# A change to a kernel

A Trainium2 kernel in Tile for eight cores. Each change is traced through the code before it is run; then its result is given, and at the end why.

## The inputs

From the reference program:

~~~python
kernel_name = 'mk_decoder_postln_d1_seqx_r8_f8d048'
~~~

The reference program's inputs, by name, type and shape, before any split over the cores:

~~~text
x: bfloat16 [32, 56, 128]
ctx_1024: bfloat16 [32, 1500, 128]
L0_attn_Wq: bfloat16 [128, 128]
L0_attn_Wk: bfloat16 [128, 128]
L0_attn_Wv: bfloat16 [128, 128]
L0_attn_Wo: bfloat16 [128, 128]
L0_attn_Ww1: bfloat16 [128, 8]
L0_attn_Ww2: bfloat16 [8, 128]
L0_attn_Wb: bfloat16 [128, 16]
L0_attn_Wf: bfloat16 [128, 16]
L0_attn_delta: bfloat16 [16]
L0_xattn_Wq: bfloat16 [128, 128]
L0_xattn_bq: bfloat16 [128]
L0_xattn_Wk: bfloat16 [128, 128]
L0_xattn_bk: bfloat16 [128]
L0_xattn_Wv: bfloat16 [128, 128]
L0_xattn_bv: bfloat16 [128]
L0_ffn_ln1_g: bfloat16 [128]
L0_ffn_ln1_b: bfloat16 [128]
L0_ffn_w_qkv: bfloat16 [128, 384]
L0_ffn_b_qkv: bfloat16 [384]
L0_ffn_w_o: bfloat16 [128, 128]
L0_ffn_b_o: bfloat16 [128]
L0_ffn_ln2_g: bfloat16 [128]
L0_ffn_ln2_b: bfloat16 [128]
L0_ffn_gate_w: bfloat16 [128, 8]
L0_ffn_gate_b: bfloat16 [8]
L0_ffn_W1: bfloat16 [8, 128, 512]
L0_ffn_b1: bfloat16 [8, 512]
L0_ffn_W2: bfloat16 [8, 512, 128]
L0_ffn_b2: bfloat16 [8, 128]
~~~

## The kernel

This version passes the check below. Parts that the changes do not touch are left out, as marked.

~~~python
import contextlib
import numpy as np
import ml_dtypes
from concourse import mybir
BF = mybir.dt.bfloat16
F32 = mybir.dt.float32
AF = mybir.ActivationFunctionType
ALU = mybir.AluOpType
AX = mybir.AxisListType
NB = 4
S = 56
D = 128
H = 16
HD = 8
NK = 1500
KC = 12
E = 8
DFF = 512
BIG = -30000.0
SCALE_HD = HD ** -0.5
EPS = 1e-5
def input_shard_spec():
    c8 = ("core_a", "core_b", "hbm")
    return {"x": (c8, None, None), "ctx_1024": (c8, None, None)}
# ... lines 25 to 37 left out
    bd = (head[:, None] == head[None, :]).astype(float)
# ... lines 39 to 59 left out
    for pp in range(2):
# ... lines 61 to 75 left out
def kernel(tc, ins, outs):
    nc = tc.nc
    out = outs[0]
    V, A, G, T = nc.vector, nc.scalar, nc.gpsimd, nc.tensor
    tabs = _consts()
    with contextlib.ExitStack() as st:
        sb = st.enter_context(tc.sbuf_pool(name="sb", bufs=1))
        ps = st.enter_context(tc.psum_pool(name="ps", bufs=7))
        pw_ = st.enter_context(tc.psum_pool(name="pw", bufs=1))
        def bank(shape, dt=F32, name="bk"):
            return ps.tile(shape, dt, name=name, tag="bank")
        def sbt(shape, dt, name):
            return sb.tile(shape, dt, name=name)
        A.preload_act_table_set("natural_log_exp_and_others")
        def load(shape, name, src, eng=nc.sync, dt=BF):
            t = sbt(shape, dt, name)
            eng.dma_start(out=t[:], in_=src)
            return t
        def row(key, n=None, lo=0):
            v = ins[key][:] if n is None else ins[key][lo:lo + n]
            return v.rearrange("(o h) -> o h", o=1)
        def col(key, lo=0, n=128):
            return ins[key][lo:lo + n].rearrange("(d o) -> d o", o=1)
# ... lines 99 to 103 left out
        Ww1 = load([128, 8], "Ww1", ins["L0_attn_Ww1"][:, :])
        Ww2 = load([8, 128], "Ww2", ins["L0_attn_Ww2"][:, :])
        Wb = load([128, 16], "Wb", ins["L0_attn_Wb"][:, :])
        Wk = load([128, 128], "Wk", ins["L0_attn_Wk"][:, :])
        Wq = load([128, 128], "Wq", ins["L0_attn_Wq"][:, :])
        Wf = load([128, 16], "Wf", ins["L0_attn_Wf"][:, :])
        dl = load([1, 16], "dl", row("L0_attn_delta"))
# ... lines 111 to 117 left out
        for pp in range(2):
# ... lines 119 to 136 left out
        def C(k):
            for i in range(2):
                if k in tabs[i][1]:
                    o, n = tabs[i][1][k]
                    return ct[i][:, o:o + n]
        ident = C("ident")
        ones = sbt([1, 128], BF, "ones")
        V.memset(ones[:], 1.0)
        onesf = sbt([1, 128], F32, "onesf")
        V.memset(onesf[:], 1.0)
# ... lines 147 to 149 left out
        V.memset(epsq[:], EPS * EPS)
        eps6 = sbt([128, 1], F32, "eps6")
        V.memset(eps6[:], 1e-6)
        with tc.manual_schedule(engines={mybir.EngineType.Pool, mybir.EngineType.DVE, mybir.EngineType.PE}):
            prall = [sbt([128, 16, 2, 8, 8], BF, "prall%d" % p) for p in range(2)]
            QS = [sbt([128, 6 * 128 + 8], BF, "QS%d" % p) for p in range(2)]
            QSv = [q[:, 0:768].rearrange("p (k b i a) -> p k b i a", k=6, b=2, i=8) for q in QS]
            Vbd = [sbt([128, 2, 8, 2, 9], BF, "Vbd%d" % p) for p in range(2)]
            P1 = [sbt([128, H, 64], BF, "P1%d" % p) for p in range(2)]
            for p in range(2):
                G.memset(prall[p][:, 9:16], 0.0)
            for p in range(2):
                V.memset(QS[p][:], 0.0)
            WbE = sbt([128, H, HD], BF, "WbE")
            G.tensor_copy(WbE[:], Wb[:].unsqueeze(2).broadcast_to([128, H, HD]))
            for p in range(2):
                G.memset(Vbd[p][:], 0.0)
                for u in range(2):
                    G.memset(Vbd[p][64 * u:64 * u + 64, :, :, u, 8:9], 1.0)
            Stf = [sbt([128, 2560], BF, "St%d" % p) for p in range(2)]
            Stv = [t[:, 0:9 * 256].rearrange("p (u s b a) -> p u s b a", u=9, s=16, b=2) for t in Stf]
            for p in range(2):
                V.tensor_copy(Stv[p][:, 0, 0:8].rearrange("p s b a -> p s (b a)"), C("vinit").unsqueeze(2).broadcast_to([128, 8, 16]))
            pxT = bank([128, 2, 128], F32, "pxT")
            xT = sbt([128, NB, 64], BF, "xT")
            for pp in range(2):
                T.matmul(pxT[:, pp, :], xn[:, pp, :], C("perm")[0:112], start=True, stop=True)
            V.tensor_copy(xT[:, 0:2].rearrange("p b c -> p (b c)"), pxT[:, 0])
            A.copy(xT[:, 2:4].rearrange("p b c -> p (b c)"), pxT[:, 1])
            pw1 = bank([8, 128], F32, "pw1")
            T.matmul(pw1[:], Ww1[:], C("ident"), start=True, stop=True)
            w1T = sbt([8, 128], BF, "w1T")
            A.copy(w1T[:], pw1[:])
            pw12 = bank([128, 128], F32, "pw12")
            T.matmul(pw12[:], w1T[:], Ww2[:], start=True, stop=True)
            W12 = sbt([128, 128], BF, "W12")
            V.tensor_copy(W12[:], pw12[:])
            lsb = sbt([128, 2, H], BF, "lsb")
            Rf = sbt([128, 2, H, 64], BF, "Rf")
            Lst = [[None, None], [None, None]]
            def logit_bank(pp, hh):
                L = bank([128, 8, 64], F32, "L")
                Lf = L[:].rearrange("p h j -> p (h j)")
                T.matmul(Lf, ident, C("causal").unsqueeze(1).broadcast_to([128, 8, 64]), start=True, stop=False, skip_group_check=True)
                T.matmul(Lf, C("onesblk"), Rf[:, pp, 8 * hh:8 * hh + 8, :].rearrange("p h j -> p (h j)"), start=False, stop=False, skip_group_check=True)
                Lst[pp][hh] = L
            def values(pp):
                pv = bank([128, 2, 128], F32, "pv")
                for e in range(2):
                    for u in range(2):
                        T.matmul(pv[64 * u:64 * u + 64, e, :], xT[:, 2 * pp + e, :], Wv[:], start=True, stop=True)
                for u in range(2):
                    A.copy(Vbd[pp][64 * u:64 * u + 64, :, :, u, 0:8],
                           pv[64 * u:64 * u + 64].rearrange("p b (k u d) -> p b k u d", u=2, d=8)[:, :, :, u, :])
            ctxT = [sbt([128, KC * 125], BF, "ctxT%d" % b) for b in range(NB)]
            Wqk = sbt([128, 128], BF, "Wqk")
            bqk = sbt([128, 1], F32, "bqk")
# ... lines 207 to 219 left out
            def ctx_unit(b, g0):
                p = bank([128, 4, 128], BF, "pc")
                for c in range(4):
                    T.transpose(p[:, c, 0:125], ctx[b][:, g0 + c, :], ident[0:125, 0:125])
                A.copy(ctxT[b][:, g0 * 125:(g0 + 4) * 125].rearrange("p (c k) -> p c k", k=125), p[:, :, 0:125])
            units = [(b, 4 * g) for b in range(NB) for g in range(3)]
            def background():
# ... lines 227 to 231 left out
                T.matmul(pWqk[:, 128:129], xWk[:], xbq[:], start=True, stop=True)
                A.copy(Wqk[:], pWqk[:, 0:128])
                A.mul(bqk[:], pWqk[:, 128:129], D ** -0.5)
                pWv = bank([128, 128], BF, "pWv")
                T.transpose(pWv[:], xWv[:], ident)
                A.copy(WvT[:], pWv[:])
                ctx_unit(*units.pop(0))
                yield
# ... lines 240 to 243 left out
                for pp in range(2):
                    ctx_unit(*units.pop(0))
                    for hh in range(2):
                        logit_bank(pp, hh)
                    yield
            def late_prep():
                with tc.issue_after(pool_mark[-1].ins):
                    G.memset(brow[:], 0.0)
                    for k in range(2):
                        G.memset(Wp[k][:], 0.0)
                        src = wqkv[:, 128 * k:128 * k + 128].rearrange("p (g i d) -> p g i d", g=4, d=8)
                        if k == 0:
                            G.tensor_scalar(out=Wp[k][:, :, :, 0:8], in0=src, scalar1=SCALE_HD, scalar2=None, op0=ALU.mult)
                        else:
                            G.tensor_copy(Wp[k][:, :, :, 0:8], src)
                    G.tensor_scalar(out=brow[:, :, :, 0:8], in0=bqkv[:].rearrange("p (g i d) -> p g i d", g=4, d=8), scalar1=SCALE_HD, scalar2=None, op0=ALU.mult)
                    for p in range(2):
                        G.memset(Vb3[p][:], 0.0)
                        for u in range(2):
                            G.memset(Vb3[p][64 * u:64 * u + 64, :, :, :, u, 8:9], 1.0)
                        G.memset(P3[p][:], 0.0)
                    G.tensor_copy(lng[:], lnp[:])
                    G.tensor_copy(identf[:], ident)
                    G.tensor_copy(gwf[:], gw[:])
                    G.tensor_copy(gbf[:], gb[:].unsqueeze(1).broadcast_to([112, 2, 8]))
                    G.tensor_copy(b1f[:], b1[:])
                yield
            def bias_prep():
                pb = bank([128, 4], F32, "pb")
                for g in range(4):
                    T.matmul(pb[:, g:g + 1], brow[:, g].rearrange("p i d -> p (i d)"), ones[:, 0:1], start=True, stop=True)
                A.copy(bq4[:], pb[:])
                pbo = bank([1, 128], F32, "pbo")
                T.matmul(pbo[:], bvc[:], w_o[:], start=True, stop=False)
                T.matmul(pbo[:], ones[:, 0:1], b_o[:], start=False, stop=True)
                A.copy(bor[:], pbo[:])
                yield
                pbb = bank([128, 128], F32, "pbb")
                T.matmul(pbb[:], onesf[:], bor[:], start=True, stop=True)
                A.copy(borb[:], pbb[:])
                yield
            warm_bank = pw_.tile([128, 512], F32, name="warm", tag="warm")
            def warm(t, reps=4):
                T.matmul(warm_bank[:, 0:128 * reps], C("bd"), t.unsqueeze(1).broadcast_to([128, reps, 128]), start=True, stop=True)
            def flip(PT, Pt, half):
                pT = bank([128, 4, 128], BF, "pT")
                for k in range(4):
                    h0 = 8 * half + 2 * k
                    T.transpose(pT[:, k, :], Pt[:, h0:h0 + 2, :].rearrange("p h j -> p (h j)"), ident)
                V.tensor_copy(PT[:, 4 * half:4 * half + 4], pT[:])
            def pv(pO, PT, Vb, half):
                for k in range(4 * half, 4 * half + 4):
                    for e in range(2):
                        T.matmul(pO[64 * e:64 * e + 64, k, :], PT[:, k, 64 * e:64 * e + 64],
                                 Vb[:, e, k].rearrange("p u d -> p (u d)"), start=True, stop=True)
            def ln_tiles(nm):
                return sbt([128, 6], F32, nm + "s"), sbt([128, 2], F32, nm + "m"), sbt([128, 2], F32, nm + "r")
            def rstd(o, mv, double=False):
                if double:
                    A.activation(o, mv[:, 1:2], AF.Ln, bias=epsq[:], scale=1.0 + EPS)
                else:
                    A.activation(o, mv[:, 1:2], AF.Ln, bias=eps5[:])
                A.activation(o, o, AF.Exp, scale=-0.5)
            def ln_apply(dst, r, m, rs, eng=None):
                (eng or V).tensor_scalar(out=dst, in0=r, scalar1=m, scalar2=rs, op0=ALU.subtract, op1=ALU.mult)
            x2 = sbt([128, 2, 128], F32, "x2")
            x3 = sbt([128, 2, 128], F32, "x3")
            xhi = sbt([128, 2, 128], BF, "xhi")
            xlo = sbt([128, 2, 128], BF, "xlo")
            h2T = sbt([128, 2, 112], BF, "h2T")
            h2Tf = sbt([128, 2, 112], F32, "h2Tf")
            last_pool, pool_mark = [None], []
            def stream(pp):
                n_ = lambda s: "%s_%d" % (s, pp)
                xTp = xT[:, 2 * pp:2 * pp + 2].rearrange("p b c -> p (b c)")
                fl = lambda t: t[:].rearrange("p b i a -> p (b i a)")
                wT = sbt([128, 2, 8, 8], BF, n_("wT"))
                bw = sbt([128, 2, 8, 8], BF, n_("bw"))
                qT = sbt([128, 2, 8, 8], BF, n_("qT"))
                sq = sbt([128, 128], BF, n_("sq"))
                zc = sbt([128, 128], F32, n_("zc"))
                ez = sbt([128, 128], F32, n_("ez"))
                li = sbt([128, 128], F32, n_("li"))
                pz = bank([128, 144], F32, "pz")
                T.matmul(pz[:, 0:128], WbE[:].rearrange("p h d -> p (h d)"), xTp, start=True, stop=True)
                pw = bank([128, 128], F32, "pw")
                T.matmul(pw[:], W12[:], xTp, start=True, stop=True)
                V.tensor_scalar(out=zc[:], in0=pz[:, 0:128], scalar1=-30.0, scalar2=None, op0=ALU.max)
                A.activation(sq[:], pw[:], AF.Square)
                V.tensor_copy(fl(wT), pw[:])
                yield
                pss = bank([128, 128], F32, "pss")
                T.matmul(pss[:], C("bd"), sq[:], start=True, stop=True)
                A.activation(ez[:], zc[:], AF.Exp, scale=-1.0)
                A.activation(ez[:], ez[:], AF.Ln, bias=1.0)
                A.activation(li[:], pss[:], AF.Ln, bias=eps6[:])
                pr = [sbt([128, 16, 2, 8], BF, n_("pr%d" % i)) for i in range(2)]
                tt = [sbt([128, 16, 2, 8], BF, n_("tt%d" % i)) for i in range(2)]
                def project(i):
                    n = 8 + i
                    wi = wT[:, :, i, :].unsqueeze(1).broadcast_to([128, n, 2, 8])
                    V.tensor_tensor(out=pr[i % 2][:, 0:n], in0=Stv[pp][:, i, 0:n], in1=wi, op=ALU.mult)
                    pd = bank([128, 16, 2, 8], F32, "pd")
                    T.matmul(pd[:, 0:n].rearrange("p s b a -> p (s b a)"), C("bd"), pr[i % 2][:, 0:n].rearrange("p s b a -> p (s b a)"), start=True, stop=True)
                    return pd
                pd = project(0)
                yield
                V.tensor_tensor(out=li[:], in0=li[:], in1=ez[:], op=ALU.add)
                A.activation(li[:], li[:], AF.Exp, scale=-1.0)
                pkq = bank([128, 2, 128], F32, "pkq")
                T.matmul(pkq[:, 0], Wk[:], xTp, start=True, stop=True)
                T.matmul(pkq[:, 1], Wq[:], xTp, start=True, stop=True)
                T.matmul(pz[:, 128:144], xTp, Wf[:], start=True, stop=False)
                T.matmul(pz[:, 128:144], ones[:], dl[:], start=False, stop=True)
                yield
                V.scalar_tensor_tensor(out=fl(bw), in0=pw[:], scalar=2.0, in1=li[:], op0=ALU.mult, op1=ALU.mult)
                A.copy(Stf[pp][:, 384:384 + 8 * 272].rearrange("p (j x) -> p j x", x=272)[:, :, 0:16].rearrange("p j (b a) -> p j b a", b=2),
                       pkq[:, 0].rearrange("p (b j a) -> p j b a", b=2, j=8))
                A.mul(fl(qT), pkq[:, 1], SCALE_HD)
                zf = pz[:, 128:144]
                az = sbt([128, 16], F32, n_("az"))
                A.activation(az[:], zf, AF.Abs)
                A.activation(az[:], az[:], AF.Exp, scale=-1.0)
                A.activation(az[:], az[:], AF.Ln, bias=1.0)
                yield
                for i in range(8):
                    n = 8 + i
                    cur, nxt = Stv[pp][:, i], Stv[pp][:, i + 1]
                    bi = bw[:, :, i, :].unsqueeze(1).broadcast_to([128, n, 2, 8])
                    qi = qT[:, :, i, :].unsqueeze(1).broadcast_to([128, n + 1, 2, 8])
                    V.tensor_tensor(out=tt[i % 2][:, 0:n], in0=pd[:, 0:n], in1=bi, op=ALU.mult)
                    yield
                    V.tensor_tensor(out=nxt[:, 0:n], in0=cur[:, 0:n], in1=tt[i % 2][:, 0:n], op=ALU.subtract)
                    yield
                    if i < 7:
                        pd = project(i + 1)
                    yield
                    if i == 0:
                        V.scalar_tensor_tensor(out=lsb[:, pp], in0=zf, scalar=0.0, in1=az[:], op0=ALU.min, op1=ALU.subtract)
                        G.tensor_tensor(out=Rf[:, pp], in0=lsb[:, pp, :].unsqueeze(2).broadcast_to([128, H, 64]),
                                        in1=C("ntri").unsqueeze(1).broadcast_to([128, H, 64]), op=ALU.mult)
                    last_pool[0] = (V if i >= 4 else G).tensor_tensor(out=prall[pp][:, 0:n + 1, :, i, :], in0=nxt[:, 0:n + 1], in1=qi, op=ALU.mult)
                    if i == 3:
                        pool_mark.append(last_pool[0])
                    if pp == 1:
                        next(bg, None)
                    yield
                fin = Stv[pp][:, 8]
                Ls = Lst[pp]
                Pe = sbt([128, 2, 8, 8], BF, n_("Pe"))
                A.copy(Pe[:], fin[:, 0:8].rearrange("p e b a -> p b a e"))
                yield
                pqt = bank([128, 2, 8, 8], F32, "pqt")
                for e in range(8):
                    T.matmul(pqt[:].rearrange("p b i a -> p (b i a)"), C("sel%d" % e), prall[pp][:, e].rearrange("p b i a -> p (b i a)"), start=(e == 0), stop=(e == 7))
                A.copy(QS[pp][:, 1:1 + 129 * 6].rearrange("p (k x) -> p k x", x=129)[:, :, 0:128].rearrange("p k (m a) -> p k m a", a=8)[:, :, :, 0],
                       pqt[:].rearrange("p b i a -> p a (b i)")[:, 1:7])
                PBD = sbt([128, 2, 5, H, 8], BF, n_("PBD"))
                for e in range(2):
                    V.tensor_tensor(out=PBD[:, e], in0=Pe[:, e, 1:6, :].unsqueeze(2).broadcast_to([128, 5, H, 8]),
                                    in1=C("bd").rearrange("p (h e) -> p h e", e=8).unsqueeze(1).broadcast_to([128, 5, H, 8]), op=ALU.mult)
                yield
                Kx = sbt([128, 2, H, 8, 6], BF, n_("Kx"))
                for e in range(2):
                    V.tensor_tensor(out=Kx[:, e], in0=fin[:, 8:16, e, 0:6].unsqueeze(1).broadcast_to([128, H, 8, 6]),
                                    in1=C("hm48").rearrange("p (h j a) -> p h j a", j=8, a=6), op=ALU.mult)
                def cross(kb):
                    for hh in range(2):
                        L4 = Ls[hh][:].rearrange("p h (j a) -> p h j a", a=8)
                        for e in range(2):
                            T.matmul(L4[64 * e:64 * e + 64, :, :, kb], QSv[pp][:, kb, e].rearrange("p i a -> p (i a)"), Kx[:, e, 8 * hh:8 * hh + 8, :, kb], start=False, stop=False, skip_group_check=True)
                def diag(a):
                    for hh in range(2):
                        L4 = Ls[hh][:].rearrange("p h (j a) -> p h j a", a=8)
                        T.matmul(L4[:, :, :, a], C("diag%d" % a), Sa[:, 8 * hh:8 * hh + 8, :], start=False, stop=False, skip_group_check=True)
                psa = bank([128, 8, H], F32, "psa")
                Sa = sbt([128, H, 8], BF, n_("Sa"))
                for kb in range(4, -1, -1):
                    na = 5 - kb
                    pR = bank([128, 2, 8, na], F32, "pR")
                    for e in range(2):
                        T.matmul(pR[:, e], PBD[:, e, kb].rearrange("p h e -> p (h e)"), QSv[pp][:, kb + 1, e, :, kb + 2:7], start=True, stop=True)
                    A.copy(QSv[pp][:, kb, :, :, kb + 2:7], pR[:])
                    if kb == 4:
                        for j in range(8):
                            T.matmul(psa[:, j, :], prall[pp][:, 8 + j].rearrange("p b i a -> p (b i a)"), C("hm"), start=True, stop=True)
                        A.copy(Sa[:], psa[:].rearrange("p j h -> p h j"))
                    elif kb == 3:
                        for a in range(3):
# ... lines 433 to 448 left out
                for hh in range(2):
                    L = Ls[hh]
# ... lines 451 to 459 left out
                PT = sbt([128, 8, 128], BF, n_("aPT"))
# ... lines 461 to 519 left out
                for c in range(3):
                    L = bank([128, 512], F32, "L2")
                    for e in range(2):
                        T.matmul(L[64 * e:64 * e + 64, 0:500], qk[:, e * 64:e * 64 + 64], ctxT[2 * pp + e][:, c * 500:c * 500 + 500], start=True, stop=True)
                    V.tensor_reduce(out=m3[:, c:c + 1], in_=L[:, 0:500], axis=AX.X, op=ALU.max, negate=False)
                    banks.append(L)
                V.tensor_reduce(out=m3[:, 3:4], in_=m3[:, 0:3], axis=AX.X, op=ALU.max, negate=True)
                yield
                PT2 = sbt([125, KC, 128], BF, n_("PT2"))
                for c in range(3):
                    if c == 1 and pp == 1:
                        yield
                    A.activation(P2[:, c * 500:c * 500 + 500], banks[c][:, 0:500], AF.Exp, bias=m3[:, 3:4], accum_out=s3[:, c:c + 1])
                    p = bank([125, 4, 128], BF, "pp2")
                    for u in range(4):
                        k = 4 * c + u
                        T.transpose(p[:, u, :], P2[:, k * 125:(k + 1) * 125], ident)
                    V.tensor_copy(PT2[:, 4 * c:4 * c + 4, :], p[:])
                rs2 = sbt([128, 1], F32, n_("rs2"))
                V.tensor_reduce(out=s3[:, 3:4], in_=s3[:, 0:3], axis=AX.X, op=ALU.add)
                V.reciprocal(rs2[:], s3[:, 3:4])
                if pp == 0:
                    yield
                pA = bank([128, 128], F32, "pA")
                for e in range(2):
                    for c in range(KC):
                        T.matmul(pA[:, 64 * e:64 * e + 64], ctx[2 * pp + e][:, c, :], PT2[:, c, 64 * e:64 * e + 64], start=(c == 0), stop=(c == KC - 1))
                AT = sbt([128, 128], BF, n_("AT"))
                V.tensor_copy(AT[:], pA[:])
                yield
                po2 = bank([128, 128], F32, "po2")
                T.matmul(po2[:], AT[:], WvT[:], start=True, stop=True)
                warm(AT[:], 2)
                r2 = sbt([128, 128], F32, n_("r2"))
                V.scalar_tensor_tensor(out=r2[:], in0=po2[:], scalar=rs2[:], in1=x1v[:], op0=ALU.mult, op1=ALU.add)
                yield
                s6, mv, rs = ln_tiles(n_("l2"))
# ... lines 557 to 575 left out
                for g in range(4):
                    T.matmul(pa[:, g, :], Wp[0][:, g].rearrange("p i d -> p (i d)"), hT[:], start=True, stop=True)
                V.tensor_tensor(out=q4[:], in0=pa[:], in1=bq4[:].unsqueeze(2).broadcast_to([128, 4, 128]), op=ALU.add)
                for g in range(4):
                    T.matmul(pc[:, g, :], Wp[1][:, g].rearrange("p i d -> p (i d)"), hT[:], start=True, stop=True)
                A.copy(k4[:], pc[:])
                ln_apply(x2[:, pp], r2[:], mv[:, 0:1], rs[:, 0:1])
                x2b = sbt([128, 128], F32, n_("x2b"))
                G.tensor_tensor(out=x2b[:], in0=x2[:, pp], in1=borb[:], op=ALU.add)
                yield
                nm3 = sbt([128, 4, 4], BF, n_("nm3"))
                P3v = P3[pp][:].rearrange("p (i g) j -> p i g j", i=4)
                Lb = [bank([128, 4, 64], F32, "L3") for i in range(4)]
                for g in range(4):
                    for i in range(4):
                        r0 = 32 * i
                        for e in range(2):
                            T.matmul(Lb[i][64 * e:64 * e + 64, g, :], q4[r0:r0 + 32, g, e * 64:e * 64 + 64], k4[r0:r0 + 32, g, e * 64:e * 64 + 64],
                                     start=(g == 0), stop=False, skip_group_check=True, tile_position=(r0, 64 * e))
                for i in range(4):
                    V.tensor_reduce(out=nm3[:, i], in_=Lb[i][:, :, 0:S], axis=AX.X, op=ALU.max, negate=True)
                    T.matmul(Lb[i][:], ident, nm3[:, i].unsqueeze(2).broadcast_to([128, 4, 64]), start=False, stop=True, skip_group_check=True)
                    A.activation(P3v[:, i, :, 0:S], Lb[i][:, :, 0:S], AF.Exp)
                    if i == 1:
                        yield
                yield
                pv3 = bank([128, 2, 128], F32, "pv")
                for e in range(2):
                    for u in range(2):
                        T.matmul(pv3[64 * u:64 * u + 64, e, :], hT[:, e * 64:e * 64 + 64], wqkv[:, 256:384], start=True, stop=True)
                for e in range(2):
                    for u in range(2):
                        A.copy(Vb3[pp][64 * u:64 * u + 64, e, :, :, u, 0:8],
                               pv3[64 * u:64 * u + 64, e].rearrange("p (k u i d) -> p u i k d", u=2, i=4, d=8)[:, u])
                PT = sbt([128, 8, 128], BF, n_("bPT"))
# ... lines 611 to 615 left out
                for half in range(2):
                    pv(pO, PT, Vb3[pp][:].rearrange("p b i k u d -> p b (i k) u d"), half)
                warm(PT[:, 7], 2)
                pO6 = pO[:].rearrange("p k (u d) -> p (k u) d", d=9)
                rc3 = sbt([128, H], F32, n_("rc3"))
# ... lines 621 to 641 left out
                rstd(rs[:, 0:1], mv)
                warm(o3T[:])
                warm(o3T[:])
                yield
                h2 = sbt([128, 128], F32, n_("h2"))
                ln_apply(h2[:], x3[:, pp], mv[:, 0:1], rs[:, 0:1])
                yield
                ptf = bank([128, 2, 64], F32, "ptf")
                T.transpose(ptf[:].rearrange("p e s -> p (e s)"), h2[:], identf[:])
                A.activation(h2T[:, pp].rearrange("p (e s) -> p e s", e=2), ptf[:, :, 0:S], AF.Identity, scale=lng[:, 2:3], bias=lng[:, 3:4])
                V.tensor_scalar(out=h2Tf[:, pp].rearrange("p (e s) -> p e s", e=2), in0=ptf[:, :, 0:S], scalar1=lng[:, 2:3], scalar2=lng[:, 3:4], op0=ALU.mult, op1=ALU.add)
                x23 = sbt([128, 128], F32, n_("x23"))
                G.tensor_tensor(out=x23[:], in0=x2[:, pp], in1=x3[:, pp], op=ALU.add)
                G.tensor_copy(xhi[:, pp], x23[:])
                G.tensor_tensor(out=xlo[:, pp], in0=x23[:], in1=xhi[:, pp], op=ALU.subtract)
                yield
            bg = background()
            live = [stream(0), stream(1)]
            def advance(rounds):
                for _ in range(rounds):
                    for s in list(live):
                        if next(s, True):
                            live.remove(s)
            advance(36)
        for _ in late_prep():
            pass
        with tc.manual_schedule(engines={mybir.EngineType.PE, mybir.EngineType.DVE, mybir.EngineType.Activation}):
            advance(8)
            bp = bias_prep()
            while live:
                advance(1)
                next(bp, None)
        h2Tv = h2T[:].rearrange("p a c -> p (a c)")
        h2Tr = h2Tf[:].rearrange("p a (c r) -> p r (a c)", r=2)
        W1v = W1[:].rearrange("p e (f c) -> p e c f", c=4)
        hids = [sbt([128, 4, 224], BF, "hid%d" % e) for e in range(E)]
        m8 = sbt([112, 2, 8], F32, "m8")
        lg = sbt([112, 2, 8], F32, "lg")
        dg = sbt([112, 2, 8], F32, "dg")
        kg = sbt([112, 2, 8], F32, "kg")
        sg = sbt([112, 2], F32, "sg")
        ew = sbt([112, 2, 8], F32, "ew")
        ewb = sbt([112, 2, 8], BF, "ewb")
        ewT = sbt([8, 2, 112], BF, "ewT")
        acc = sbt([112, 2, 128], F32, "acc")
        def first_layer(e, n_dve):
            for c2 in range(2):
                ph = bank([128, 2, 224], F32, "ph")
                for u in range(2):
                    T.matmul(ph[:, u, :], W1v[:, e, 2 * c2 + u, :], h2Tv, start=True, stop=True)
                for u in range(2):
                    c = 2 * c2 + u
                    if c < 4 - n_dve:
                        A.activation(hids[e][:, c, :], ph[:, u, :], AF.Relu, bias=b1f[:, e, c:c + 1])
                    else:
                        V.tensor_scalar(out=hids[e][:, c, :], in0=ph[:, u, :], scalar1=b1f[:, e, c:c + 1], scalar2=0.0, op0=ALU.add, op1=ALU.max)
        def second_layer(e, prev):
            po = (pw_ if e % 2 else ps).tile([112, 2, 128], F32, name="po", tag="warm" if e % 2 else "bank")
            hv = hids[e][:].rearrange("f c (p r) -> f c r p", r=2)
            for r in range(2):
                for c in range(4):
                    T.matmul(po[:, r, :], hv[:, c, r], W2[:, e, c, :], start=(c == 0), stop=(c == 3))
            for r in range(2):
                V.scalar_tensor_tensor(out=acc[:, r, :], in0=po[:, r, :], scalar=ew[:, r, e:e + 1], in1=prev[:, r, :], op0=ALU.mult, op1=ALU.add)
        with tc.manual_schedule(engines={mybir.EngineType.PE, mybir.EngineType.DVE, mybir.EngineType.Activation}):
            first_layer(0, 0)
            pg = bank([112, 2, 8], F32, "pg")
            for r in range(2):
                T.matmul(pg[:, r, :], h2Tr[:, r], gwf[:], start=True, stop=True)
            V.tensor_tensor(out=lg[:], in0=pg[:], in1=gbf[:], op=ALU.add)
            for r in range(2):
                V.max(out=m8[:, r, :], in_=lg[:, r, :])
            V.tensor_tensor(out=dg[:], in0=lg[:], in1=m8[:, :, 0:1].broadcast_to([112, 2, 8]), op=ALU.subtract)
            V.tensor_tensor(out=kg[:], in0=lg[:], in1=m8[:, :, 1:2].broadcast_to([112, 2, 8]), op=ALU.is_ge)
            A.activation(dg[:], dg[:], AF.Exp)
            first_layer(1, 2)
            V.tensor_tensor(out=dg[:], in0=dg[:], in1=kg[:], op=ALU.mult)
            V.tensor_reduce(out=sg[:], in_=dg[:], axis=AX.X, op=ALU.add)
            V.reciprocal(sg[:], sg[:])
            V.tensor_tensor(out=ew[:], in0=dg[:], in1=sg[:].unsqueeze(2).broadcast_to([112, 2, 8]), op=ALU.mult)
            V.tensor_copy(ewb[:], ew[:])
            pb2 = bank([112, 2, 128], F32, "pb2")
            for r in range(2):
                for pp in range(2):
                    for k, xx in enumerate((xhi, xlo)):
                        T.matmul(pb2[:, r, :], C("pr%d%d" % (pp, r)), xx[:, pp], start=(pp == 0 and k == 0 and r == 0), stop=False, skip_group_check=True)
            first_layer(2, 2)
            pe_ = bank([8, 2, 128], BF, "pe")
            for r in range(2):
                T.transpose(pe_[:, r, 0:112], ewb[:, r, :], ident[0:112, 0:112])
            V.tensor_copy(ewT[:], pe_[:, :, 0:112])
            first_layer(3, 1)
            for r in range(2):
                T.matmul(pb2[:, r, :], ewT[:, r], b2[:], start=False, stop=True, skip_group_check=True)
            A.copy(acc[:], pb2[:])
            second_layer(0, acc)
            for e in range(4, E):
                first_layer(e, 1 if e < 6 else 0)
                second_layer(e - 3, acc)
            for e in range(E - 3, E):
                second_layer(e, acc)
            yb = sbt([112, 2, 128], BF, "yb")
            s6 = sbt([112, 2, 6], F32, "s6")
            mv = sbt([112, 2, 2], F32, "mv")
# ... lines 746 to 748 left out
            for r in range(2):
                V.bn_aggr(out=mv[:, r], in_=s6[:, r])
            A.activation(rsf[:], mv[:, :, 1], AF.Ln, bias=eps5[0:112])
            A.activation(rsf[:], rsf[:], AF.Exp, scale=-0.5)
            for r in range(2):
                ln_apply(yb[:, r, :], acc[:, r], mv[:, r, 0:1], rsf[:, r:r + 1])
        every = sbt([112, 8, 256], BF, "every")
        with tc.collective(replica_groups=[list(range(8))], shared_outs=[every[:]], sems=1) as cc:
            (recv,) = cc.sems
            cc.remote_dma_broadcast_einops(every[:], yb[:].rearrange("p a d -> p (a d)"), remote_sem=recv, repeat="R p f -> S p R f")
# ... lines 759 to 762 left out
~~~

## The check

Each version is built for the chip and then run in the instruction-level simulator with its race detector on. The run must end, and the outputs must be finite and agree with the reference within bounds. A version can fail by a data race, a semaphore race, a deadlock, NaN or inf, wrong values, a read of memory that it has not written, or a refusal by the build. The simulator fills memory that was never written with NaN and refuses most reads of bytes that still belong to an earlier tile. Tile gives a tile its slot at its first write; tiles of one tag take their slots in the order in which the code first writes them, while other ready work may be reordered; a deadlock over slots is found when the kernel is built.

## Change 1, to the kernel above

~~~diff
--- before.py
+++ after.py
@@ -158,6 +158,7 @@
             P1 = [sbt([128, H, 64], BF, "P1%d" % p) for p in range(2)]
             for p in range(2):
                 G.memset(prall[p][:, 9:16], 0.0)
+                G.memset(prall[p][:, 0:9, :, :, 7].rearrange("p s b i -> p (s b) i"), 0.0)
             for p in range(2):
                 V.memset(QS[p][:], 0.0)
             WbE = sbt([128, H, HD], BF, "WbE")
@@ -170,20 +171,58 @@
             Stv = [t[:, 0:9 * 256].rearrange("p (u s b a) -> p u s b a", u=9, s=16, b=2) for t in Stf]
             for p in range(2):
                 V.tensor_copy(Stv[p][:, 0, 0:8].rearrange("p s b a -> p s (b a)"), C("vinit").unsqueeze(2).broadcast_to([128, 8, 16]))
+            pw1 = bank([8, 128], F32, "pw1")
+            T.matmul(pw1[:], Ww1[:], C("ident"), start=True, stop=True)
+            w1T = sbt([8, 128], BF, "w1T")
+            A.copy(w1T[:], pw1[:])
             pxT = bank([128, 2, 128], F32, "pxT")
             xT = sbt([128, NB, 64], BF, "xT")
             for pp in range(2):
                 T.matmul(pxT[:, pp, :], xn[:, pp, :], C("perm")[0:112], start=True, stop=True)
-            V.tensor_copy(xT[:, 0:2].rearrange("p b c -> p (b c)"), pxT[:, 0])
-            A.copy(xT[:, 2:4].rearrange("p b c -> p (b c)"), pxT[:, 1])
-            pw1 = bank([8, 128], F32, "pw1")
-            T.matmul(pw1[:], Ww1[:], C("ident"), start=True, stop=True)
-            w1T = sbt([8, 128], BF, "w1T")
-            A.copy(w1T[:], pw1[:])
+            V.tensor_copy(xT[:].rearrange("p b c -> p (b c)"), pxT[:].rearrange("p a c -> p (a c)"))
+            xTf = xT[:].rearrange("p b c -> p (b c)")
             pw12 = bank([128, 128], F32, "pw12")
             T.matmul(pw12[:], w1T[:], Ww2[:], start=True, stop=True)
             W12 = sbt([128, 128], BF, "W12")
-            V.tensor_copy(W12[:], pw12[:])
+            A.copy(W12[:], pw12[:])
+            pz = bank([128, 288], F32, "pz")
+            T.matmul(pz[:, 0:256], WbE[:].rearrange("p h d -> p (h d)"), xTf, start=True, stop=True)
+            pw = bank([128, 256], F32, "pw")
+            T.matmul(pw[:], W12[:], xTf, start=True, stop=True)
+            fl = lambda t: t[:].rearrange("p b i a -> p (b i a)")
+            wTa = sbt([128, NB, 8, 8], BF, "wT")
+            bwa = sbt([128, NB, 8, 8], BF, "bw")
+            qTa = sbt([128, NB, 8, 8], BF, "qT")
+            sq = sbt([128, 256], BF, "sq")
+            zc = sbt([128, 256], F32, "zc")
+            ez = sbt([128, 256], F32, "ez")
+            li = sbt([128, 256], F32, "li")
+            az = sbt([128, 32], F32, "az")
+            V.tensor_scalar(out=zc[:], in0=pz[:, 0:256], scalar1=-30.0, scalar2=None, op0=ALU.max)
+            A.activation(sq[:], pw[:], AF.Square)
+            A.activation(ez[:], zc[:], AF.Exp, scale=-1.0)
+            V.tensor_copy(fl(wTa), pw[:])
+            pss = bank([128, 256], F32, "pss")
+            T.matmul(pss[:], C("bd"), sq[:], start=True, stop=True)
+            V.tensor_scalar(out=ez[:], in0=ez[:], scalar1=1.0, scalar2=None, op0=ALU.add)
+            V.scalar_tensor_tensor(out=li[:], in0=pss[:], scalar=1e-6, in1=ez[:], op0=ALU.add, op1=ALU.mult)
+            A.activation(li[:], li[:], AF.Ln)
+            A.activation(li[:], li[:], AF.Exp, scale=-1.0)
+            pkq = bank([128, 2, 256], F32, "pkq")
+            T.matmul(pkq[:, 0], Wk[:], xTf, start=True, stop=True)
+            T.matmul(pkq[:, 1], Wq[:], xTf, start=True, stop=True)
+            for pp in range(2):
+                o = pz[:, 256 + 16 * pp:272 + 16 * pp]
+                T.matmul(o, xT[:, 2 * pp:2 * pp + 2].rearrange("p b c -> p (b c)"), Wf[:], start=True, stop=False)
+                T.matmul(o, ones[:], dl[:], start=False, stop=True)
+            for pp in range(2):
+                A.copy(Stf[pp][:, 384:384 + 8 * 272].rearrange("p (j x) -> p j x", x=272)[:, :, 0:16].rearrange("p j (b a) -> p j b a", b=2),
+                       pkq[:, 0, 128 * pp:128 * pp + 128].rearrange("p (b j a) -> p j b a", b=2, j=8))
+            A.mul(fl(qTa), pkq[:, 1], SCALE_HD)
+            zf = pz[:, 256:288]
+            A.activation(az[:], zf, AF.Abs)
+            A.activation(az[:], az[:], AF.Exp, scale=-1.0)
+            A.activation(az[:], az[:], AF.Ln, bias=1.0)
             lsb = sbt([128, 2, H], BF, "lsb")
             Rf = sbt([128, 2, H, 64], BF, "Rf")
             Lst = [[None, None], [None, None]]
@@ -247,7 +286,7 @@
                         logit_bank(pp, hh)
                     yield
             def late_prep():
-                with tc.issue_after(pool_mark[-1].ins):
+                with tc.issue_after(last_pool[0].ins):
                     G.memset(brow[:], 0.0)
                     for k in range(2):
                         G.memset(Wp[k][:], 0.0)
@@ -312,79 +351,41 @@
             xlo = sbt([128, 2, 128], BF, "xlo")
             h2T = sbt([128, 2, 112], BF, "h2T")
             h2Tf = sbt([128, 2, 112], F32, "h2Tf")
-            last_pool, pool_mark = [None], []
+            last_pool = [None]
             def stream(pp):
                 n_ = lambda s: "%s_%d" % (s, pp)
-                xTp = xT[:, 2 * pp:2 * pp + 2].rearrange("p b c -> p (b c)")
-                fl = lambda t: t[:].rearrange("p b i a -> p (b i a)")
-                wT = sbt([128, 2, 8, 8], BF, n_("wT"))
-                bw = sbt([128, 2, 8, 8], BF, n_("bw"))
-                qT = sbt([128, 2, 8, 8], BF, n_("qT"))
-                sq = sbt([128, 128], BF, n_("sq"))
-                zc = sbt([128, 128], F32, n_("zc"))
-                ez = sbt([128, 128], F32, n_("ez"))
-                li = sbt([128, 128], F32, n_("li"))
-                pz = bank([128, 144], F32, "pz")
-                T.matmul(pz[:, 0:128], WbE[:].rearrange("p h d -> p (h d)"), xTp, start=True, stop=True)
-                pw = bank([128, 128], F32, "pw")
-                T.matmul(pw[:], W12[:], xTp, start=True, stop=True)
-                V.tensor_scalar(out=zc[:], in0=pz[:, 0:128], scalar1=-30.0, scalar2=None, op0=ALU.max)
-                A.activation(sq[:], pw[:], AF.Square)
-                V.tensor_copy(fl(wT), pw[:])
-                yield
-                pss = bank([128, 128], F32, "pss")
-                T.matmul(pss[:], C("bd"), sq[:], start=True, stop=True)
-                A.activation(ez[:], zc[:], AF.Exp, scale=-1.0)
-                A.activation(ez[:], ez[:], AF.Ln, bias=1.0)
-                A.activation(li[:], pss[:], AF.Ln, bias=eps6[:])
-                pr = [sbt([128, 16, 2, 8], BF, n_("pr%d" % i)) for i in range(2)]
-                tt = [sbt([128, 16, 2, 8], BF, n_("tt%d" % i)) for i in range(2)]
+                wT, bw, qT = (t[:, 2 * pp:2 * pp + 2] for t in (wTa, bwa, qTa))
+                pr = [sbt([128, 16, 2, 7], BF, n_("pr%d" % i)) for i in range(2)]
+                tt = [sbt([128, 16, 2, 7], BF, n_("tt%d" % i)) for i in range(2)]
                 def project(i):
                     n = 8 + i
-                    wi = wT[:, :, i, :].unsqueeze(1).broadcast_to([128, n, 2, 8])
-                    V.tensor_tensor(out=pr[i % 2][:, 0:n], in0=Stv[pp][:, i, 0:n], in1=wi, op=ALU.mult)
-                    pd = bank([128, 16, 2, 8], F32, "pd")
+                    wi = wT[:, :, i, 0:7].unsqueeze(1).broadcast_to([128, n, 2, 7])
+                    V.tensor_tensor(out=pr[i % 2][:, 0:n], in0=Stv[pp][:, i, 0:n, :, 0:7], in1=wi, op=ALU.mult)
+                    pd = bank([128, 16, 2, 7], F32, "pd")
                     T.matmul(pd[:, 0:n].rearrange("p s b a -> p (s b a)"), C("bd"), pr[i % 2][:, 0:n].rearrange("p s b a -> p (s b a)"), start=True, stop=True)
                     return pd
                 pd = project(0)
-                yield
-                V.tensor_tensor(out=li[:], in0=li[:], in1=ez[:], op=ALU.add)
-                A.activation(li[:], li[:], AF.Exp, scale=-1.0)
-                pkq = bank([128, 2, 128], F32, "pkq")
-                T.matmul(pkq[:, 0], Wk[:], xTp, start=True, stop=True)
-                T.matmul(pkq[:, 1], Wq[:], xTp, start=True, stop=True)
-                T.matmul(pz[:, 128:144], xTp, Wf[:], start=True, stop=False)
-                T.matmul(pz[:, 128:144], ones[:], dl[:], start=False, stop=True)
-                yield
-                V.scalar_tensor_tensor(out=fl(bw), in0=pw[:], scalar=2.0, in1=li[:], op0=ALU.mult, op1=ALU.mult)
-                A.copy(Stf[pp][:, 384:384 + 8 * 272].rearrange("p (j x) -> p j x", x=272)[:, :, 0:16].rearrange("p j (b a) -> p j b a", b=2),
-                       pkq[:, 0].rearrange("p (b j a) -> p j b a", b=2, j=8))
-                A.mul(fl(qT), pkq[:, 1], SCALE_HD)
-                zf = pz[:, 128:144]
-                az = sbt([128, 16], F32, n_("az"))
-                A.activation(az[:], zf, AF.Abs)
-                A.activation(az[:], az[:], AF.Exp, scale=-1.0)
-                A.activation(az[:], az[:], AF.Ln, bias=1.0)
+                if pp == 1:
+                    V.scalar_tensor_tensor(out=fl(bwa), in0=pw[:], scalar=2.0, in1=li[:], op0=ALU.mult, op1=ALU.mult)
                 yield
                 for i in range(8):
                     n = 8 + i
                     cur, nxt = Stv[pp][:, i], Stv[pp][:, i + 1]
-                    bi = bw[:, :, i, :].unsqueeze(1).broadcast_to([128, n, 2, 8])
-                    qi = qT[:, :, i, :].unsqueeze(1).broadcast_to([128, n + 1, 2, 8])
+                    bi = bw[:, :, i, 0:7].unsqueeze(1).broadcast_to([128, n, 2, 7])
+                    qi = qT[:, :, i, 0:7].unsqueeze(1).broadcast_to([128, n + 1, 2, 7])
                     V.tensor_tensor(out=tt[i % 2][:, 0:n], in0=pd[:, 0:n], in1=bi, op=ALU.mult)
                     yield
-                    V.tensor_tensor(out=nxt[:, 0:n], in0=cur[:, 0:n], in1=tt[i % 2][:, 0:n], op=ALU.subtract)
+                    V.tensor_tensor(out=nxt[:, 0:n, :, 0:7], in0=cur[:, 0:n, :, 0:7], in1=tt[i % 2][:, 0:n], op=ALU.subtract)
                     yield
                     if i < 7:
                         pd = project(i + 1)
                     yield
                     if i == 0:
-                        V.scalar_tensor_tensor(out=lsb[:, pp], in0=zf, scalar=0.0, in1=az[:], op0=ALU.min, op1=ALU.subtract)
+                        if pp == 0:
+                            V.scalar_tensor_tensor(out=lsb[:].rearrange("p a h -> p (a h)"), in0=zf, scalar=0.0, in1=az[:], op0=ALU.min, op1=ALU.subtract)
                         G.tensor_tensor(out=Rf[:, pp], in0=lsb[:, pp, :].unsqueeze(2).broadcast_to([128, H, 64]),
                                         in1=C("ntri").unsqueeze(1).broadcast_to([128, H, 64]), op=ALU.mult)
-                    last_pool[0] = (V if i >= 4 else G).tensor_tensor(out=prall[pp][:, 0:n + 1, :, i, :], in0=nxt[:, 0:n + 1], in1=qi, op=ALU.mult)
-                    if i == 3:
-                        pool_mark.append(last_pool[0])
+                    (V if i >= 6 else G).tensor_tensor(out=prall[pp][:, 0:n + 1, :, i, 0:7], in0=nxt[:, 0:n + 1, :, 0:7], in1=qi, op=ALU.mult)
                     if pp == 1:
                         next(bg, None)
                     yield
@@ -400,12 +401,12 @@
                        pqt[:].rearrange("p b i a -> p a (b i)")[:, 1:7])
                 PBD = sbt([128, 2, 5, H, 8], BF, n_("PBD"))
                 for e in range(2):
-                    V.tensor_tensor(out=PBD[:, e], in0=Pe[:, e, 1:6, :].unsqueeze(2).broadcast_to([128, 5, H, 8]),
+                    (G if e * pp else V).tensor_tensor(out=PBD[:, e], in0=Pe[:, e, 1:6, :].unsqueeze(2).broadcast_to([128, 5, H, 8]),
                                     in1=C("bd").rearrange("p (h e) -> p h e", e=8).unsqueeze(1).broadcast_to([128, 5, H, 8]), op=ALU.mult)
                 yield
                 Kx = sbt([128, 2, H, 8, 6], BF, n_("Kx"))
                 for e in range(2):
-                    V.tensor_tensor(out=Kx[:, e], in0=fin[:, 8:16, e, 0:6].unsqueeze(1).broadcast_to([128, H, 8, 6]),
+                    last_pool[0] = (G if e * pp else V).tensor_tensor(out=Kx[:, e], in0=fin[:, 8:16, e, 0:6].unsqueeze(1).broadcast_to([128, H, 8, 6]),
                                     in1=C("hm48").rearrange("p (h j a) -> p h j a", j=8, a=6), op=ALU.mult)
                 def cross(kb):
                     for hh in range(2):
@@ -538,8 +539,7 @@
                 rs2 = sbt([128, 1], F32, n_("rs2"))
                 V.tensor_reduce(out=s3[:, 3:4], in_=s3[:, 0:3], axis=AX.X, op=ALU.add)
                 V.reciprocal(rs2[:], s3[:, 3:4])
-                if pp == 0:
-                    yield
+                yield
                 pA = bank([128, 128], F32, "pA")
                 for e in range(2):
                     for c in range(KC):
@@ -596,8 +596,6 @@
                     V.tensor_reduce(out=nm3[:, i], in_=Lb[i][:, :, 0:S], axis=AX.X, op=ALU.max, negate=True)
                     T.matmul(Lb[i][:], ident, nm3[:, i].unsqueeze(2).broadcast_to([128, 4, 64]), start=False, stop=True, skip_group_check=True)
                     A.activation(P3v[:, i, :, 0:S], Lb[i][:, :, 0:S], AF.Exp)
-                    if i == 1:
-                        yield
                 yield
                 pv3 = bank([128, 2, 128], F32, "pv")
                 for e in range(2):
@@ -662,11 +660,12 @@
                     for s in list(live):
                         if next(s, True):
                             live.remove(s)
-            advance(36)
-        for _ in late_prep():
-            pass
+            advance(33)
         with tc.manual_schedule(engines={mybir.EngineType.PE, mybir.EngineType.DVE, mybir.EngineType.Activation}):
-            advance(8)
+            advance(3)
+            for _ in late_prep():
+                pass
+            advance(13)
             bp = bias_prep()
             while live:
                 advance(1)
@@ -681,7 +680,6 @@
         kg = sbt([112, 2, 8], F32, "kg")
         sg = sbt([112, 2], F32, "sg")
         ew = sbt([112, 2, 8], F32, "ew")
-        ewb = sbt([112, 2, 8], BF, "ewb")
         ewT = sbt([8, 2, 112], BF, "ewT")
         acc = sbt([112, 2, 128], F32, "acc")
         def first_layer(e, n_dve):
@@ -719,24 +717,23 @@
             V.tensor_reduce(out=sg[:], in_=dg[:], axis=AX.X, op=ALU.add)
             V.reciprocal(sg[:], sg[:])
             V.tensor_tensor(out=ew[:], in0=dg[:], in1=sg[:].unsqueeze(2).broadcast_to([112, 2, 8]), op=ALU.mult)
-            V.tensor_copy(ewb[:], ew[:])
             pb2 = bank([112, 2, 128], F32, "pb2")
             for r in range(2):
                 for pp in range(2):
                     for k, xx in enumerate((xhi, xlo)):
                         T.matmul(pb2[:, r, :], C("pr%d%d" % (pp, r)), xx[:, pp], start=(pp == 0 and k == 0 and r == 0), stop=False, skip_group_check=True)
             first_layer(2, 2)
-            pe_ = bank([8, 2, 128], BF, "pe")
-            for r in range(2):
-                T.transpose(pe_[:, r, 0:112], ewb[:, r, :], ident[0:112, 0:112])
-            V.tensor_copy(ewT[:], pe_[:, :, 0:112])
-            first_layer(3, 1)
+            first_layer(3, 2)
+            pe_ = pw_.tile([8, 2, 112], F32, name="pe", tag="warm")
+            for r in range(2):
+                T.transpose(pe_[:, r, :], ew[:, r, :], identf[0:112, 0:112])
+            V.tensor_copy(ewT[:], pe_[:])
             for r in range(2):
                 T.matmul(pb2[:, r, :], ewT[:, r], b2[:], start=False, stop=True, skip_group_check=True)
             A.copy(acc[:], pb2[:])
             second_layer(0, acc)
             for e in range(4, E):
-                first_layer(e, 1 if e < 6 else 0)
+                first_layer(e, 1 if e < 5 else 0)
                 second_layer(e - 3, acc)
             for e in range(E - 3, E):
                 second_layer(e, acc)
~~~

### Trace

1. Hunks in order.
- prall: an added Pool memset zeroes column a=7 of s 0..8.
- Prologue: pw1 moves up. The per-stream projections become shared tiles (pz [128,288], pw, pss [128,256], pkq [128,2,256], tag "bank"; wTa, bwa, qTa, sq, zc, ez, li, az in SBUF).
- late_prep: its mark is now `last_pool[0]`.
- stream: the prologue is cut to one yield. pr, tt and pd shrink to 7 columns, and the nxt and prall writes cover 0:7. lsb is written once, for both streams.
- PBD and Kx: e=1, pp=1 goes to Pool, and last_pool is set at Kx.
- Yields: one after rs2 becomes unconditional, and the one at i==1 goes.
- Schedule: advance(33), advance(3), late_prep, advance(13).
- Tail: ewb is dropped, pe_ becomes F32 in tag "warm", and the n_dve counts change.

2. The prall memset. The tile is [128,16,2,8,8], with element steps 128 for s, 64 for b, 8 for i and 1 for a. The slice 0:9 at a=7 regroups to (s b) with step 64 and count 18, then i with step 8, so the view is regular. Rows 9..15 have their own whole memset. At i=0 the product writes rows 0:9, at i=3 rows 0:12, at i=7 rows 0:16, each at columns 0:7. The sel and psa matmuls read all eight columns: column 7 comes from one of the two memsets, columns 0:7 from the products or, for s above 8+i, from the memset of 9:16. Every prall byte has a writer.

3. Bank sizes and slots in the prologue. pz takes 288*4 = 1152 bytes, pw and pss 1024, pkq 2*256*4 = 2048, exactly one bank. The first writes run pw1, pxT, pw12, pz, pw, pss, pkq: seven tiles for seven slots. The eighth is pd of stream 0, needing a free slot such as that of pw1, whose last reader is `A.copy(w1T[:], pw1[:])`. The ninth, pd of stream 1, needs another free slot, such as that of pxT, released by the V copy into xT. None of these releases depends on the tile that waits for it.

4. Accumulation in pz. Could the second `start=True` in columns 256.. harm earlier data? The Trainium skill (PSUM) says the first matmul of a group clears only the written bits of the bank, not the data. Columns 0:256 are finished, and the pp=0 pair closes before the pp=1 pair starts, so nothing still open loses its bits.

5. Order of bwa. Round 1 runs stream 0 (project(0)), then stream 1 (project(0), then bwa). The first reader, tt of stream 0 at i=0, comes in round 2. lsb is written by stream 0 in round 5, before stream 1's Rf in that round. Both writers precede their readers.

6. Operand legality. li reads pss from PSUM and ez from SBUF; bwa reads pw from PSUM and li from SBUF; lsb reads zf from PSUM and az from SBUF. Each has one PSUM tensor input. The Pool forms of PBD and Kx read Pe, fin and constants and touch no PSUM. The new li is Exp(-Ln((pss+1e-6)*(1+ez))), algebraically the former sum of logs; with zc at least -30 the product stays finite in fp32.

7. The seven-column state. Stf is [128,2560], viewed as u=9, s=16, b=2, a=8. Its printed writers now are:
- `V.tensor_copy(Stv[p][:, 0, 0:8]...)`: u=0, s 0..7, all a.
- `A.copy(Stf[pp][:, 384:384 + 8 * 272]...)`: at 384+272j, 16 elements. 384 = 256+128 is u=1, s=8; 656 = 512+144 is u=2, s=9; j=7 gives 2288 = 2048+240, u=8, s=15. All a.
- `out=nxt[:, 0:n, :, 0:7]`: u=i+1, s 0..7+i, columns 0..6 only.

No printed line clears Stf.

8. Who reads column 7 of the state? project reads `Stv[pp][:, i, 0:n, :, 0:7]`; the subtract reads `cur[:, 0:n, :, 0:7]`; the q product reads `nxt[:, 0:n + 1, :, 0:7]`; Kx reads 0:6. Those all stay inside written columns. One line outside the hunks remains: `A.copy(Pe[:], fin[:, 0:8].rearrange("p e b a -> p b a e"))`, with `fin = Stv[pp][:, 8]`.

9. Following that read. It takes u=8, s 0..7, b 0..1, a 0..7. Trip i=7 has n=15 and writes u=8, s 0..14, a 0..6; the key copy at u=8 supplies only s=15. For s=0, b=0, a=7 the element is 8*256+7 = 2055. No printed writer covers it: the last subtract covers 2048..2054, then 2056..2062. Sixteen elements per partition (8 s by 2 b) are therefore unwritten. Before the change, the subtract wrote all eight columns, so this copy was covered.

10. Could an earlier owner or unseen line supply those bytes? Pool "sb" has bufs=1 and St0 and St1 are separately named, so each has its own storage. The gaps between Stf's creation and the read hold tile allocations and background internals; no printed name there clears St, and the vinit copy covers only u=0. The read meets never-written memory, which the simulator holds as NaN.

11. Does the value reach an output? PBD takes `Pe[:, e, 1:6, :]`, and Pe's a=7 row is otherwise unused in the printed lines. The output may stay finite, but the copy itself reads unwritten bytes and puts NaN into Pe, in round 34, on any schedule. The check names such a read as a failure.

12. late_prep. Round 1 plus 8*4 rounds ends the loop at 33; round 34 does Pe, 35 PBD, 36 Kx. The last assignment to last_pool in round 36 is stream 1, e=1, where `G if e * pp else V` gives G. The mark exists and is on Pool. bias_prep now starts after 49 rounds; how this stands to the first use of bq4 depends on yields in partly left-out lines, so it stays open.

13. Tail. pe_ is F32, its input ew is F32 and identf is F32, written in late_prep; 2*112*4 = 896 bytes fits a bank. It takes the "warm" slot after the last warm matmul and is released by the ewT copy, before second_layer(1) needs that slot. Program order closes this one.

14. Weighing. The slot order, bwa, the Pool mark and pe_ hold; bias_prep's distance is unresolved. The Pe copy reading column 7 of u=8 is certain on every schedule and comes before bias_prep. The forecast is a read of never-written memory, with NaN on the way as the nearest other label; a pass remains possible only if an unused NaN in Pe is tolerated.

Verdict before the run: it reads memory that it has not written, or goes out of bounds (chance of passing: 14 in 100).

### Result

The version read memory that it had not written, or went out of bounds.

~~~text
concourse.bass_interp.WorkerFailure: Worker process crashed during simulation: 1 (exit code 1), 2 (exit code 1), 3 (exit code 1), 4 (exit code 1), 5 (exit code 1), 6 (exit code 1), 7 (exit code 1), 8 (exit code 1)
Worker 1 raised RuntimeError: Attempt to read data for sbuf tensor St0_203 (id: 51) accessed memory that's partially uninitialized
(The other workers' errors are in this exception's `raised`, and on stderr.)
~~~

## Trying a fix

Steps 8 to 11 found this fault. Worker 1's St0_203 is Stf[0], read by `A.copy(Pe[:], ...)`; its sixteen column-7 elements at u=8 are unwritten. The copy must stop at column 6, since PBD needs only 1:6; clearing the state would add needless writes.

~~~diff
--- before.py
+++ after.py
@@ -393,5 +393,5 @@
                 Ls = Lst[pp]
                 Pe = sbt([128, 2, 8, 8], BF, n_("Pe"))
-                A.copy(Pe[:], fin[:, 0:8].rearrange("p e b a -> p b a e"))
+                A.copy(Pe[:, :, 0:7], fin[:, 0:8, :, 0:7].rearrange("p e b a -> p b a e"))
                 yield
                 pqt = bank([128, 2, 8, 8], F32, "pqt")
~~~

The last subtract writes exactly columns 0:7 of s 0..14 at u=8, so the narrowed copy meets written bytes in both streams. Both sides have shape [128, 2, 7, 8]. Pe's column 7 stays unwritten, but PBD reads only 1:6; a left-out reader would be the new risk. The later start of bias_prep against bq4 could still show a second fault. The patch adds no tile, bank or wait, so a pass is likely. Chance of passing: 80 in 100.

The patched version passed the check.

The run confirms the narrowed copy for the check; the patched version was not run on a chip. This cures the fault: the unwritten bytes are no longer read. It adds no order and gives up nothing of the change. "sixteen column-7 elements at u=8" counts those that the copy reads per partition; over s 0..14 and two b, thirty are unwritten. No printed line reads the others, so none needs mending.

## Why change 1 failed

The rule comes from the message: the simulator refuses a copy's read of SBUF bytes that no instruction wrote, whether or not the values are used later.

In the earlier passing kernel the subtract wrote `nxt[:, 0:n]`, all eight columns, so the full-width copy into `Pe` met written bytes.

On a chip the stray values would reach only row a=7 of `Pe`, which `Pe[:, e, 1:6, :]` skips. By the code only the checker objects; a chip was not run.

The trace in hindsight. The forecast was right. Steps 7 to 9 decided it: the list of writers, then element 2055 and the 16 unwritten elements per partition that the copy reads, all of which recount correctly.

Step 11 is false in "puts NaN into Pe": the message shows the read itself refused, so nothing was copied. Step 14 repeats this in "a pass remains possible only if an unused NaN in Pe is tolerated"; the refusal does not depend on how the value is used later.

Step 10 rested partly on left-out lines; the message, which calls the tensor partially uninitialized, supports it. Step 12 left the place of `bias_prep` open. The patched version keeps that schedule and passes, which settles it for the check. No second fault showed.

To carry over. When a change narrows the columns that a loop writes in a state tile, every later read of that tile has to be checked against the narrower range, including a full-width copy outside the edited loop whose extra columns are never used.
